# A change to a kernel

A Trainium2 kernel in raw Bass. Each change is traced through the code before it is run; then its result is given, and at the end why.

## The inputs

The reference program's inputs, by name, type and shape:

~~~text
x: float32 [16, 64, 512]
ctx_4096: float32 [16, 64, 512]
pos_BxS2: int32 [16, 64]
mask_BxSxS2_ik0: int32 [16, 64, 64]
mask_1x1xSxS2_ff0: float32 [1, 1, 64, 64]
g_xattn: float32 [2]
g_ffn: float32 [2]
L0_xattn_Wq: float32 [512, 4096]
L0_xattn_Wk: float32 [512, 1024]
L0_xattn_Wv: float32 [512, 1024]
L0_xattn_Wo: float32 [4096, 512]
L0_ffn_gate_w: float32 [16, 512]
L0_ffn_u: float32 [896, 512]
L0_ffn_g: float32 [896, 512]
L0_ffn_d: float32 [512, 896]
L1_xattn_Wq: float32 [4096, 512]
L1_xattn_Wk: float32 [1024, 512]
L1_xattn_Wv: float32 [1024, 512]
L1_xattn_Wo: float32 [512, 4096]
L1_xattn_q_norm_w: float32 [128]
L1_xattn_k_norm_w: float32 [128]
L1_ffn_A: float32 [4, 16, 512]
L1_ffn_B: float32 [4, 512, 16]
L1_ffn_Wr: float32 [4, 512]
~~~

## The kernel

This version passes the check below. Parts that the changes do not touch are left out, as marked.

~~~python
from contextlib import ExitStack
import concourse.bass as bass
import numpy as np
from concourse import mybir
P = 128
B, S, E = 16, 64, 512
T = B * S
NT = T // P
KC = E // P
H, G, D = 32, 8, 128
J = H // G
GB = 4
# ... lines 13 to 47 left out
def build(nc, x, ctx_t, pos, mask0, mask1, gate_in, wq0, wq1, wk0, wk1, wv0, wv1, wo0, wo1, up_t, rglu_t, down_t,
# ... lines 49 to 62 left out
    with stack:
# ... lines 64 to 161 left out
        for per_unit, names in ((1, "scored s_turned s_masked mx_part s_max s_shifted p_exp sm_part sm_all p_rec "
                                    "p_normed p_turned p_hi p_lo"),
                                (J, "q_done q_rot o_done o_hi o_lo y_done y_added")):
            for name in names.split():
# ... lines 166 to 553 left out
        def kv_dve(dve):
            c = kv
            half_d = D // 2
            def rotate_key(cb, n, i):
                half = i % 2
                tok = slice(half * HALF, (half + 1) * HALF)
                bank = kv_banks[i % 4]
                dve.wait_ge(c["tile"], NT * n + i + 1)
                if cb or i >= 2:
                    dve.wait_ge(c["k_staged0"], NT * cb + max(i - 1, 0))
                if cb and i < 2:
                    dve.wait_ge(c["k_t"], NT * cb)
                nc.vector.tensor_tensor(k_t1[:, i % 2, :], bank[:, :], cos_q[:, tok], ALU.mult).then_inc(c["k_cos"], 1)
                nc.vector.tensor_tensor(k_t2[0:half_d, i % 2, :], bank[half_d:D, :], sin_q[half_d:D, tok], ALU.mult).then_inc(c["k_cos"], 1)
                nc.vector.tensor_tensor(k_t2[half_d:D, i % 2, :], bank[0:half_d, :], sin_q[0:half_d, tok], ALU.mult).then_inc(c["k_read0"], 1)
            def normed_key(cb, n, i):
                dve.wait_ge(c["k_sq"], NT * cb + i + 1)
                nc.vector.tensor_reduce(k_ss[:, 0, :], k_sq[:, :].rearrange("p (g d) -> p g d", g=GB), AX, ALU.add).then_inc(c["k_ssq"], 1)
                dve.wait_ge(c["k_rms"], NT * cb + i + 1)
                nc.vector.reciprocal(k_ss[:, 2, :], k_ss[:, 1, :]).then_inc(c["k_rrms"], 1)
                dve.wait_ge(c["k_rrms"], NT * cb + i + 1)
                if i >= 2:
                    dve.wait_ge(c["k_t"], NT * cb + i - 1)
                else:
                    dve.wait_ge(c["k_staged0"], NT * (cb + 1))
                nc.vector.tensor_tensor(k_t1[:, i % 2, :].rearrange("p (g d) -> p g d", g=GB), kv_banks[i % 4].rearrange("p (g d) -> p g d", g=GB),
                                        wide(k_ss[:, 2, :], D), ALU.mult).then_inc(c["k_done1"], 1)
            for n in range(LATE):
                kind, lay, cb = BLOCKS[n]
                if n == 1:
                    dve.wait_ge(prep["tables"], 4)
                for i in range(NT):
                    if kind == "v":
                        kv_values_lo(dve, n, i)
                    elif lay == 0:
                        rotate_key(cb, n, i)
                    else:
                        normed_key(cb, n, i)
                    if n == 2:
                        ln_stat(dve, lns[0], i, lambda i: (prep["x"], 16))
                    if n == 2 and i == NT - 1:
                        dve.wait_ge(att[0]["mask_in"], 16)
                        nc.vector.tensor_scalar(offset0[:, :, :, :, :], mask_i[:, :, :, :, :], 0.0, MASKED, ALU.is_equal, ALU.mult).then_inc(att[0]["masks"], 1)
                    if n == 3 and i in (2, 5):
                        ln_rs(dve, lns[0], i // 5)
                        if i == 5:
                            ln_norm(dve, lns[0], 0)
                            ln_norm(dve, lns[0], 1)
                    if n == 4 and i < NT // 2:
                        if i + 1 < NT // 2:
                            ln_norm(dve, lns[0], 2 * i + 2)
                            ln_norm(dve, lns[0], 2 * i + 3)
                        ln_low(dve, lns[0], 2 * i)
                        ln_low(dve, lns[0], 2 * i + 1)
        def att_load_wq(sp, lay, g):
            sp.dma_start(wq_raw[:, :, :], WQ[lay][g]).then_inc(att[lay]["wq_in"], 16)
        def att_wq_high(act, lay, g, j):
            c = att[lay]
            act.wait_ge(*c("wq_in", 16 * (g + 1)))
            if not (isinstance(g, int) and g == 0):
                act.wait_ge(*c("q_done", 8 * g - J + j + 1))
            nc.scalar.activation(wq_hi[:, :, j * D:(j + 1) * D], wq_raw[:, :, j * D:(j + 1) * D], ACT.Copy).then_inc(c["wq_hi"], 1)
        def att_wq_low(pool, lay, g, j):
            c = att[lay]
            pool.wait_ge(*c("wq_hi", 4 * g + j + 1))
            nc.gpsimd.tensor_tensor(wq_lo[:, :, j * D:(j + 1) * D], wq_raw[:, :, j * D:(j + 1) * D],
                                    wq_hi[:, :, j * D:(j + 1) * D].bitcast(F32), ALU.subtract).then_inc(c["wq_lo"], 1)
        def att_wq_split(sp, lay, n):
            sp.wait_ge(*att[lay]("wq_hi", 4 * n))
            sp.wait_ge(*att[lay]("wq_lo", 4 * n))
        def first_scores(lay, g, h):
            return lay == 0 and isinstance(g, int) and (g, h) == (0, 1)
        def second_first_scores(lay, g, h):
            return lay == 1 and isinstance(g, int) and (g, h) == (0, 1)
        def last_step(lay, g, h):
            return lay == 1 and isinstance(g, int) and (g, h) == (G - 1, 1)
# ... lines 630 to 636 stand in the diff
            c = att[lay]
            if lay == 0:
                if isinstance(u, int) and u == 0:
                    eng.wait_ge(*c("masks", 1))
                eng.wait_ge(*c("s_turned", u + 1))
                sc = s_sb.rearrange("p (t j n) -> p t j n", t=PAIRS, j=J)
                m = offset0[:, h, :, :, :].rearrange("p t a k -> p t (a k)").unsqueeze(2).to_broadcast([P, PAIRS, J, S])
            else:
                eng.wait_ge(*c("s_scaled", u + 1))
                sc = s_sb.rearrange("p (n k) -> p n k", k=S)
                m = mask1_sb.rearrange("p a k -> p (a k)").unsqueeze(1).to_broadcast([P, PAIRS * J, S])
            eng.tensor_tensor(sc, sc, m, ALU.add).then_inc(c["s_masked"], 1)
        def att_shift(eng, lay, u):
            c = att[lay]
            eng.wait_ge(*c("s_max", u + 1))
            sc = s_sb.rearrange("p (n k) -> p n k", k=QB)
            eng.tensor_tensor(sc, sc, wide(mx_c[:, :], QB), ALU.subtract).then_inc(c["s_shifted"], 1)
        def att_normalise(eng, lay, u):
            c = att[lay]
            eng.wait_ge(*c("p_rec", u + 1))
            pr = p_sb.rearrange("p (n k) -> p n k", k=QB)
            eng.tensor_tensor(pr, pr, wide(p_rec[:, :], QB), ALU.mult).then_inc(c["p_normed"], 1)
        def att_probs_low(eng, lay, u):
            c = att[lay]
            eng.wait_ge(*c("p_hi", u + 1))
            eng.tensor_tensor(p_lo[:, :], pT[:, :], p_hi[:, :].bitcast(F32), ALU.subtract).then_inc(c["p_lo"], 1)
        def att_sync(sp, lay):
            c = att[lay]
            def load_wo(g):
                sp.dma_start(wo_raw[:, :, :], WO[lay][g]).then_inc(c["wo_in"], 16)
            def load_k(g, h):
                sp.dma_start(kT[:, h, :], kT_dram[lay, g, :, h * HALF:(h + 1) * HALF]).then_inc(c[f"k_in{h}"], 16)
            def load_v(g):
                sp.dma_start(v_hi[:, :, :].bitcast(F32), v_hi_dram[lay, g].rearrange("p (i d) -> p i d", d=D)).then_inc(c["v_in"], 16)
                sp.dma_start(v_lo[:, :, :].bitcast(F32), v_lo_dram[lay, g].rearrange("p (i d) -> p i d", d=D)).then_inc(c["v_in"], 16)
            def wo_split(n):
                sp.wait_ge(*c("wo_hi", 4 * n))
                sp.wait_ge(*c("wo_lo", 4 * n))
            if lay == 0:
                sp.wait_ge(kv["k_spilled"], 16 * KEY_SPILLS[4])
            else:
                sp.wait_ge(moe["u_done"], 2 * NT)
            load_k(0, 0)
            load_k(0, 1)
            if lay == 0:
                for part in LATE_PARTS:
                    kv_sync_late(sp, part)
                sp.wait_ge(kv["v_spilled"], 16 * 2 * GB * LATE_VALUES)
                sp.wait_ge(kv["tile"], NT * len(BLOCKS))
                load_v(0)
                sp.wait_ge(kv["v_late"], LATE_SPILLS)
            if lay:
                sp.dma_start(mask1_sb[:, :, :], mask1).then_inc(c["mask_in"], 16)
                sp.dma_start(qk_in[:, :], qk_norm).then_inc(c["qk_in"], 16)
            load_wo(0)
            if lay == 0:
                moe_load_g(sp)
            else:
                load_v(0)
                sp.wait_ge(moe["down"], NT)
                lora_load(sp)
            if lay:
                att_wq_split(sp, lay, 1)
                att_load_wq(sp, lay, 1)
            sp.wait_ge(*c("scored", 1))
            load_k(1, 0)
            att_wq_split(sp, lay, 2)
            att_load_wq(sp, lay, 2)
            def steady(g, wq, k):
                wo_split(g)
                load_wo(g)
                sp.wait_ge(*c("scored", 2 * g))
                load_k(g, 1)
                if k:
                    sp.wait_ge(*c("scored", 2 * g + 1))
                    load_k(g + 1, 0)
# ... lines 713 to 744 left out
        def att_pe(pe, lay, beside):
# ... lines 746 to 787 left out
            def values(u, h, g):
                pe.wait_ge(*c("p_hi", u + 1))
                pe.wait_ge(*c("p_lo", u + 1))
                pe.wait_ge(*c("v_in", 32 * (g + 1)))
                closing = isinstance(u, int) and u >= 2 * G - 2
                if isinstance(u, int) and u == 0:
                    if lay == 0:
                        pe.wait_ge(kv["v_lo"], 2 * NT * NB)
                    else:
                        pe.wait_ge(lora["a_mean"], 1)
                elif not closing:
                    pe.wait_ge(*c("y_added", 4 * u))
                for half in range(2):
                    if closing:
                        pe.wait_ge(*c("y_added", 4 * u - 2 + half if u < 2 * G - 1 else 4 * u - 3 + 2 * half))
                    for tt in range(2):
                        t = 2 * half + tt
                        cols = slice(t * JS, (t + 1) * JS)
                        for n, (v_part, p_part) in enumerate(((v_hi, p_hi), (v_hi, p_lo), (v_lo, p_hi))):
                            for par in range(2):
                                rows = slice(par * S, (par + 1) * S)
                                last = nc.tensor.matmul(ps_b[2 * half + par][:, tt * JS:(tt + 1) * JS], v_part[rows, h * PAIRS + t, :],
                                                        p_part[rows, cols], start=n == 0, stop=n == 2)
                                if tt == 1 and n == 2:
                                    last.then_inc(c["o_done"], 1)
            def project_out(u, h, g, t):
                if t % 2 == 0:
                    pe.wait_ge(*c("o_hi", 4 * u + t + 2))
                    pe.wait_ge(*c("o_lo", 4 * u + t + 2))
                if t == 0 and h == 0:
                    pe.wait_ge(*c("wo_hi", 4 * g + 4))
                    pe.wait_ge(*c("wo_lo", 4 * g + 4))
                for j in range(J):
                    hi, lo = wo_parts(lay, g, j)
                    last = three(out_bank(u, t)[:, :], o_hi[:, t, j, :], o_lo[:, t, j, :], hi, lo, j == 0, j == J - 1)
                last.then_inc(c["y_done"], 1)
            def step(g, h, do_project, do_score, do_finish, next_wq):
                us, up = 2 * g + h - 1, 2 * g + h - 2
                if before_closing(lay, g, h):
                    return
                if lay == 0 and isinstance(g, int) and (g, h) == (0, 0):
                    kv_late_tile(pe, 0)
                    kv_late_tile(pe, 1)
                    kv_keys_t(pe, NB - 1, NT - 1)
                    project(0, 0, 0)
                    project(0, 0, 1)
                    kv_late_tile(pe, 2)
                    project(0, 0, 2)
                    project(0, 0, 3)
                    kv_late_tile(pe, 3)
                    kv_late_tile(pe, 4)
                    return
                if first_scores(lay, g, h):
                    score(0, 0, 0)
                    project(0, 1, 0)
                    kv_late_tile(pe, 5)
                    project(0, 1, 1)
                    kv_late_tile(pe, 6)
                    kv_late_tile(pe, 7)
                    project(0, 1, 2)
                    project(0, 1, 3)
                    return
                if lay == 0 and isinstance(g, int) and (g, h) == (1, 0):
                    project(1, 0, 0)
                    project(1, 0, 1)
                    score(1, 1, 0)
                    values(0, 0, 0)
                    project(1, 0, 2)
                    project(1, 0, 3)
                    for t in range(PAIRS):
                        project_out(0, 0, 0, t)
                    return
                if second_first_scores(lay, g, h):
                    lora_mean_pe(pe, True)
                if do_score and lay:
                    if not (isinstance(g, int) and (g, h) == (1, 0)):
                        square_sums(us, 1 - h)
                    score(us, 1 - h, g if h else g - 1)
                    if do_finish and values_ahead(lay, g, h):
                        values(up, h, g - 1)
                at_first = lay and isinstance(g, int) and (g, h) == (0, 0)
                if do_project:
# ... lines 870 to 875 stand in the diff
                    project(g, h, 1)
                    if at_first:
                        ln_turn(pe, lns[2], PAIRS)
                        ln_turn(pe, lns[2], PAIRS + 1)
                    project(g, h, 2)
                    if at_first:
                        ln_turn(pe, lns[2], PAIRS + 2)
                        ln_turn(pe, lns[2], PAIRS + 3)
                if do_finish and not values_ahead(lay, g, h):
                    values(up, h, g - 1)
                if do_project:
                    project(g, h, 3)
                for t in range(PAIRS):
                    if second_first_scores(lay, g, h) and t == 1:
                        lora_mean_pe(pe, False)
                        square_sums(us + 1, 1)
                    if do_finish:
                        project_out(up, h, g - 1, t)
            if lay == 0:
                pe.wait_ge(*lns[0]("lo", NT))
            else:
                pe.wait_ge(*lns[2]("lo", PAIRS))
            att_steps(pe, step)
            last = 2 * G - 1
            if lay:
                square_sums(last - 1, 0)
                score(last - 1, 0, G - 1)
                project(G - 1, 1, 0)
            else:
                project(G - 1, 1, 0)
                score(last - 1, 0, G - 1)
            project(G - 1, 1, 1)
            project(G - 1, 1, 2)
            values(last - 2, 1, G - 2)
            project(G - 1, 1, 3)
            project_out(last - 2, 1, G - 2, 0)
            if lay:
                square_sums(last, 1)
                score(last, 1, G - 1)
                project_out(last - 2, 1, G - 2, 1)
            else:
                project_out(last - 2, 1, G - 2, 1)
                score(last, 1, G - 1)
            project_out(last - 2, 1, G - 2, 2)
            for n in range(2):
                if n and lay:
                    lora_turn(pe, 0)
                values(last - 1 + n, n, G - 1)
                project_out(last - 2 + n, 1 - n, G - 2 + n, PAIRS - 1)
                for t in range(PAIRS if n else PAIRS - 1):
                    project_out(last - 1 + n, n, G - 1, t)
                    for i in LN_BESIDE[t] if n and lay == 0 else ():
                        ln_turn(pe, lns[1], i)
                    beside(n, t)
        def att_act(act, lay, beside):
            c = att[lay]
            def wo_high(g, j):
                act.wait_ge(*c("wo_in", 16 * (g + 1)))
                if not (isinstance(g, int) and g in (0, G - 1)):
                    act.wait_ge(*c("y_done", 8 * g))
                nc.scalar.activation(wo_parts(lay, g, j)[0], wo_raw[:, j, :], ACT.Copy).then_inc(c["wo_hi"], 1)
            def queries(u, h, j):
                act.wait_ge(*c("q_done", 4 * u + j + 1))
                if j == 0 and not (isinstance(u, int) and u == 0):
                    act.wait_ge(*c("ssq", u))
                bank = query_bank(lay, h, j)
                nc.scalar.activation(q_sq[:, j, :], bank[:, :], ACT.Square).then_inc(c["q_sq"], 1)
                nc.scalar.activation(qT[:, h, j, :], bank[:, :], ACT.Copy, scale=qk_w[:, 0:1]).then_inc(c["q_rot"], 1)
            def norms(u):
                act.wait_ge(*c("ssq_all", u + 1))
                if not (isinstance(u, int) and u == 0):
                    act.wait_ge(*c("s_scaled", u))
                nc.scalar.activation(r_q[:, :], r_s[:, :], ACT.Ln, bias=eps_rms[:, 0:1]).then_inc(c["r_ln"], 1)
                act.wait_ge(*c("r_ln", u + 1))
                nc.scalar.activation(r_q[:, :], r_q[:, :], ACT.Exp, bias=zero_b[:, 0:1], scale=-0.5).then_inc(c["r_q"], 1)
            def last_sums(u):
                act.wait_ge(*c("ssq_t", u + 1))
                sums_of = r_t.rearrange("p (n q) -> p n q", q=QB)
                for k in range(4):
                    for qh in range(2):
                        src = 2 * (k // 2) + qh
                        last = nc.scalar.activation(r_s[k * QB:(k + 1) * QB, qh * NQ // 2:(qh + 1) * NQ // 2],
                                                    sums_of[src * QB:(src + 1) * QB, :, 0], ACT.Copy)
                last.then_inc(c["ssq_all"], 1)
            def exponentials(u):
                act.wait_ge(*c("s_shifted", u + 1))
                nc.scalar.activation(p_sb[:, :], s_sb[:, :], ACT.Exp, bias=zero_b[:, 0:1],
                                     scale=1.0 if lay else Q_SCALE).then_inc(c["p_exp"], 1)
            def probs_high(u):
                act.wait_ge(*c("p_turned", u + 1))
                if not (isinstance(u, int) and u == 0):
                    act.wait_ge(*c("o_done", 4 * u))
                nc.scalar.activation(p_hi[:, :], pT[:, :], ACT.Copy).then_inc(c["p_hi"], 1)
            def out_high(u, n):
                half, par = divmod(n, 2)
                act.wait_ge(*c("o_done", 4 * u + n + 1))
                if isinstance(u, int) and u >= 2 * G - 2 and n == 2:
                    act.wait_ge(*c("y_done", 4 * u))
                nc.scalar.activation(o_hi[:, 2 * half:2 * half + 2, :, par * S:(par + 1) * S],
                                     ps_b[n].rearrange("p (t j q) -> p t j q", t=2, j=J), ACT.Copy).then_inc(c["o_hi"], 1)
            def output_copy(u, t):
                if t == 0:
                    act.wait_ge(*c("wo_lo", 4 * G))
                act.wait_ge(*c("y_done", 4 * u + t + 1))
                nc.scalar.activation(wo_raw[:, t, :], ps_b[t][:, :], ACT.Copy, scale=gates[:, 0:1]).then_inc(c["y_added"], 1)
            def step(g, h, do_project, do_score, do_finish, next_wq):
                uq, us, up = 2 * g + h, 2 * g + h - 1, 2 * g + h - 2
                if lay == 0 and isinstance(g, int) and (g, h) == (0, 0):
                    kv_values_hi(act, LATE, 0)
                    kv_values_hi(act, LATE, 1)
                    kv_stage_keys(act, NB - 1, NT - 1)
                    kv_values_hi(act, LATE, 2)
                    kv_values_hi(act, LATE, 3)
                    kv_values_hi(act, LATE, 4)
                    act.wait_ge(prep["gates_in"], 16)
                    nc.scalar.activation(gates[:, :], gates_in[:, :], ACT.Tanh, bias=zero_b[:, 0:1]).then_inc(prep["gates"], 1)
                    return
                if first_scores(lay, g, h):
                    kv_values_hi(act, LATE, 5)
                    exponentials(0)
                    att_wq_high(act, 0, 1, 0)
                    kv_values_hi(act, LATE, 6)
                    att_wq_high(act, 0, 1, 1)
                    kv_values_hi(act, LATE, 7)
                    att_wq_high(act, 0, 1, 2)
                    att_wq_high(act, 0, 1, 3)
                    probs_high(0)
                    for j in range(J):
                        wo_high(0, j)
                    return
                if do_finish and h == 0 and not (isinstance(g, int) and g == 1):
                    for j in range(J):
                        wo_high(g - 1, j)
                query_ahead = do_score and do_project and lay and h == 0 and not (isinstance(g, int) and g == 1)
                if query_ahead:
                    queries(uq, 0, 0)
                if do_score and lay:
                    norms(us)
# ... lines 1014 to 1020 stand in the diff
                            exponentials(us)
                    if do_project and lay:
                        if not (query_ahead and j == 0) and not (isinstance(g, int) and (g, h, j) == (1, 0, 0)):
                            queries(uq, h, j)
                        if isinstance(g, int) and (g, h) == (0, 0):
                            wo_high(0, j)
                        if isinstance(g, int) and (g, h) == (0, 0) and j in (1, 2):
                            ln_high(act, lns[2], PAIRS + 2 * j - 2)
                            ln_high(act, lns[2], PAIRS + 2 * j - 1)
                    if next_wq and j < 3:
                        att_wq_high(act, lay, g + 1, j)
                if do_score and not (before_closing(lay, g, h) or second_first_scores(lay, g, h)):
                    exponentials(us)
                if last_group(g, h):
                    for j in range(J):
                        wo_high(G - 1, j)
                if next_wq:
                    att_wq_high(act, lay, g + 1, 3)
                if last_step(lay, g, h):
                    last_sums(us + 1)
                    norms(us + 1)
                if lay == 0 and before_closing(lay, g, h):
                    output_copy(up, 0)
                    output_copy(up, 1)
                if do_score:
                    probs_high(us)
                if lay == 0 and before_closing(lay, g, h):
                    output_copy(up, 2)
                if second_first_scores(lay, g, h):
                    lora_mean_act(act)
                    queries(uq + 1, 0, 0)
            if lay:
                nc.scalar.preload_act_table_set("natural_log_exp_and_others")
                act.wait_ge(*c("qk_w", 1))
            att_steps(act, step)
            last = 2 * G - 1
            out_high(last - 1, 0)
            out_high(last - 1, 1)
            exponentials(last)
            out_high(last - 1, 2)
            out_high(last - 1, 3)
            beside(0, -1)
            probs_high(last)
            if lay == 0:
                nc.scalar.preload_act_table_set("sqrt_and_others")
            else:
                lora_x_act(act, 0)
            for n in range(4):
                out_high(last, n)
            beside(1, -1)
            if lay:
                return
            ln_sd(act, lns[1], 0)
            for t in range(PAIRS):
                for i in LN_BESIDE[t]:
                    ln_high(act, lns[1], i)
                beside(1, t)
        def att_pool(pool, lay):
            c = att[lay]
            def wo_low(g, j):
                pool.wait_ge(*c("wo_hi", 4 * g + j + 1))
                hi, lo = wo_parts(lay, g, j)
                nc.gpsimd.tensor_tensor(lo, wo_raw[:, j, :], hi.bitcast(F32), ALU.subtract).then_inc(c["wo_lo"], 1)
            def rotate(u, h, j):
                pool.wait_ge(*c("q_read", 4 * u + j + 1))
                if isinstance(u, int) and (u, j) == (0, 0):
                    pool.wait_ge(kv["k_spilled"], 16 * KEY_SPILLS[4])
                nc.gpsimd.tensor_tensor(qT[:, h, j, :], q_t1[:, j % 2, :], q_t2[:, j % 2, :], ALU.add).then_inc(c["q_rot"], 1)
            def step(g, h, do_project, do_score, do_finish, next_wq):
                uq, us = 2 * g + h, 2 * g + h - 1
                def added(j):
                    if do_project and lay == 0:
                        rotate(uq, h, j)
                def split(wo, wq):
                    for j in wo if do_finish and h == 0 and not (isinstance(g, int) and g == 1) else ():
                        wo_low(g - 1, j)
                    for j in wq if next_wq else ():
                        att_wq_low(pool, lay, g + 1, j)
                if first_scores(lay, g, h):
                    att_shift(pool, lay, us)
                    added(0)
                    split((), (0,))
                    att_normalise(pool, lay, us)
                    added(1)
                    split((), (1,))
                    added(2)
                    split((), (2,))
                    added(3)
                    split((), (3,))
                    return
                if second_first_scores(lay, g, h):
                    for j in range(J):
                        att_wq_low(pool, lay, 1, j)
                    lora_center(pool)
                    return
                if lay and isinstance(g, int) and (g, h) == (0, 0):
                    for j in range(J):
                        wo_low(0, j)
                    return
                if lay == 0 and isinstance(g, int) and (g, h) == (1, 0):
                    added(0)
                    for j in range(J):
                        wo_low(0, j)
                    added(1)
                    added(2)
                    att_shift(pool, lay, us)
                    added(3)
                    att_normalise(pool, lay, us)
                    att_probs_low(pool, lay, us)
                    return
                if before_closing(lay, g, h):
                    wo_low(G - 1, 2)
                    wo_low(G - 1, 3)
                split((0, 1), ())
                added(0)
                split((2,), (0,))
# ... lines 1137 to 1148 stand in the diff
                if do_score:
                    att_normalise(pool, lay, us)
                split((), (3,))
                if last_group(g, h):
                    wo_low(G - 1, 0)
                    wo_low(G - 1, 1)
                if do_score and lay == 0 and not before_closing(lay, g, h):
                    att_probs_low(pool, lay, us)
            if lay:
                pool.wait_ge(*c("mask_in", 16))
            att_steps(pool, step)
            if lay:
                lora_pool(pool)
            else:
                for t in range(PAIRS - 1):
                    pool.wait_ge(*c("y_added", 4 * (2 * G - 3) + t + 1))
                    nc.gpsimd.tensor_tensor(x_sb[:, PAIRS + t, :], x_sb[:, PAIRS + t, :], wo_raw[:, t, :], ALU.add).then_inc(c["x_part"], 1)
                pool.wait_ge(*c("p_lo", 2 * G))
        def att_dve(dve, lay, beside):
            c = att[lay]
            def rotate(u, h, j):
                n = 4 * u + j
                dve.wait_ge(*c("q_done", n + 1))
                if not (isinstance(u, int) and n < 2):
                    dve.wait_ge(*c("q_rot", n - 1))
                elif n == 0:
                    dve.wait_ge(kv["k_t"], NT * NB)
                tok = slice(h * HALF, (h + 1) * HALF)
                half = D // 2
                nc.vector.tensor_tensor(q_t1[:, j % 2, :], ps_q[j % 2][:, :], cos_q[:, tok], ALU.mult).then_inc(c["q_cos"], 1)
                nc.vector.tensor_tensor(q_t2[0:half, j % 2, :], ps_q[j % 2][half:D, :], sin_q[half:D, tok], ALU.mult).then_inc(c["q_cos"], 1)
                nc.vector.tensor_tensor(q_t2[half:D, j % 2, :], ps_q[j % 2][0:half, :], sin_q[0:half, tok], ALU.mult).then_inc(c["q_read"], 1)
            def turn_scores(u, h):
                dve.wait_ge(*c("scored", u + 1))
                nc.vector.transpose(s_sb[:, :], ps_s[:, :]).then_inc(c["s_turned"], 1)
                if lay == 0 and not (isinstance(u, int) and u == 2 * G - 1):
                    att_mask(dve, lay, u, h)
            def turn_sums(u, h):
                dve.wait_ge(*c("ssq", u + 1))
                nc.vector.transpose(r_t[:, :], sums_bank(h)[:, :]).then_inc(c["ssq_t"], 1)
                if isinstance(u, int) and u == 2 * G - 1:
                    return
                dve.wait_ge(*c("ssq_t", u + 1))
                if not (isinstance(u, int) and u == 0):
                    dve.wait_ge(*c("r_ln", u))
                sums_of = r_t.rearrange("p (n q) -> p n q", q=QB)
                for k in range(4):
                    for qh in range(2):
                        src = 2 * (k // 2) + qh
                        last = nc.vector.tensor_copy(r_s[k * QB:(k + 1) * QB, qh * NQ // 2:(qh + 1) * NQ // 2],
                                                     sums_of[src * QB:(src + 1) * QB, :, 0])
                last.then_inc(c["ssq_all"], 1)
            def scale_scores(u):
                dve.wait_ge(*c("r_q", u + 1))
                dve.wait_ge(*c("s_turned", u + 1))
                sc = s_sb.rearrange("p (n a k) -> p n a k", a=2, k=QB)
                factors = r_q.rearrange("p (a n) -> p n a", a=2).unsqueeze(3).to_broadcast([P, NQ // 2, 2, QB])
                nc.vector.tensor_tensor(sc, sc, factors, ALU.mult).then_inc(c["s_scaled"], 1)
            def with_other(dst, src, op):
                for k in range(4):
                    own, other = slice(k * QB, (k + 1) * QB), slice((k ^ 1) * QB, ((k ^ 1) + 1) * QB)
                    last = nc.vector.tensor_tensor(dst[own, :], src[own, :], src[other, :], op)
                return last
            def maxima(u):
                dve.wait_ge(*c("s_masked", u + 1))
                nc.vector.tensor_reduce(mx_a[:, :], s_sb.rearrange("p (n k) -> p n k", k=QB), AX, ALU.max).then_inc(c["mx_part"], 1)
                dve.wait_ge(*c("mx_part", u + 1))
                with_other(mx_c, mx_a, ALU.max).then_inc(c["s_max"], 1)
            def sums(u):
                dve.wait_ge(*c("p_exp", u + 1))
                nc.vector.tensor_reduce(sm_a[:, :], p_sb.rearrange("p (n k) -> p n k", k=QB), AX, ALU.add).then_inc(c["sm_part"], 1)
                dve.wait_ge(*c("sm_part", u + 1))
                with_other(sm_c, sm_a, ALU.add).then_inc(c["sm_all"], 1)
                dve.wait_ge(*c("sm_all", u + 1))
                nc.vector.reciprocal(p_rec[:, :], sm_c[:, :]).then_inc(c["p_rec"], 1)
            def turn_probs(u):
                dve.wait_ge(*c("p_normed", u + 1))
# ... lines 1226 to 1238 left out
                    dve.wait_ge(*c("y_added", 4 * u if not (isinstance(u, int) and u == 2 * G - 2) else 4 * u - 4))
                i = h * PAIRS + t
                if lay == 0 and isinstance(u, int) and u == 2 * G - 1 and t < PAIRS - 1:
                    dve.wait_ge(c["x_part"], t + 1)
                nc.vector.scalar_tensor_tensor(x_sb[:, i, :], out_bank(u, t)[:, :], gates[:, lay:lay + 1], x_sb[:, i, :],
                                               ALU.mult, ALU.add).then_inc(c["y_added"], 1)
            def step(g, h, do_project, do_score, do_finish, next_wq):
                uq, us, up = 2 * g + h, 2 * g + h - 1, 2 * g + h - 2
                if before_closing(lay, g, h):
                    return
                def rotated(j):
                    if do_project and lay == 0:
                        rotate(uq, h, j)
                def end(t):
                    if do_finish:
                        add_output(up, h, t)
                if first_scores(lay, g, h):
                    turn_scores(us, 1 - h)
                    maxima(us)
                    rotated(0)
                    kv_values_lo(dve, LATE, 5)
                    sums(us)
                    rotated(1)
                    kv_values_lo(dve, LATE, 6)
                    kv_values_lo(dve, LATE, 7)
                    rotated(2)
                    rotated(3)
                    turn_probs(us)
                    return
                if second_first_scores(lay, g, h):
                    turn_sums(us, 1 - h)
                    turn_scores(us, 1 - h)
                    scale_scores(us)
                    dve.wait_ge(*c("mask_in", 16))
                    att_mask(dve, lay, us, 1 - h)
                    maxima(us)
                    att_shift(dve, lay, us)
                    sums(us)
                    att_normalise(dve, lay, us)
                    turn_probs(us)
                    turn_sums(us + 1, h)
                    att_probs_low(dve, lay, us)
                    return
                if lay == 0 and isinstance(g, int) and (g, h) == (0, 0):
                    kv_values_lo(dve, LATE, 0)
                    kv_values_lo(dve, LATE, 1)
                    rotated(0)
                    rotated(1)
                    kv_values_lo(dve, LATE, 2)
                    rotated(2)
                    rotated(3)
                    kv_values_lo(dve, LATE, 3)
                    kv_values_lo(dve, LATE, 4)
                    return
                if lay == 0 and isinstance(g, int) and (g, h) == (1, 0):
                    rotated(0)
                    att_probs_low(dve, lay, up)
                    rotated(1)
                    turn_scores(us, 1 - h)
                    out_low(up, 0)
                    out_low(up, 1)
                    maxima(us)
                    rotated(2)
                    out_low(up, 2)
                    out_low(up, 3)
                    rotated(3)
                    end(0)
                    sums(us)
                    end(1)
                    end(2)
                    turn_probs(us)
                    end(3)
                    return
                rotated(0)
                if do_score:
                    if lay and not (isinstance(g, int) and (g, h) == (1, 0)):
                        turn_sums(us, 1 - h)
# ... lines 1316 to 1328 stand in the diff
                rotated(3)
                end(0)
                if do_score:
                    sums(us)
                end(1)
                end(2)
                if do_score:
                    turn_probs(us)
                end(3)
                if do_score and lay:
                    att_probs_low(dve, lay, us)
            if lay:
                dve.wait_ge(*c("qk_in", 16))
                nc.vector.tensor_tensor(qk_w[:, :], qk_in[:, 0:1], qk_in[:, 1:2], ALU.mult).then_inc(c["qk_w"], 1)
                ln_stat(dve, lns[2], NT - 1, lambda i: (moe["x_added"], i + 1))
                ln_rs(dve, lns[2], 1)
                ln_second(dve, lns[2])
            att_steps(dve, step)
            last, ln = 2 * G - 1, lns[2 * lay + 1]
            added = lambda i: c("y_added", 2 * (G - 1) * PAIRS + i + 1)
            if lay:
                turn_sums(last - 1, 0)
                turn_scores(last - 1, 0)
                scale_scores(last - 1)
            else:
                rotate(last, 1, 0)
                turn_scores(last - 1, 0)
                rotate(last, 1, 1)
            maxima(last - 1)
            out_low(last - 2, 0)
            out_low(last - 2, 1)
            if lay == 0:
                rotate(last, 1, 2)
                rotate(last, 1, 3)
                sums(last - 1)
            out_low(last - 2, 2)
            out_low(last - 2, 3)
            if lay:
                sums(last - 1)
            if lay:
                add_output(last - 2, 1, 0)
                turn_sums(last, 1)
            turn_probs(last - 1)
            turn_scores(last, 1)
            if lay:
                scale_scores(last)
            att_probs_low(dve, lay, last - 1)
            if lay:
                add_output(last - 2, 1, 1)
                att_mask(dve, lay, last, 1)
                add_output(last - 2, 1, 2)
            else:
                att_mask(dve, lay, last, 1)
            maxima(last)
            att_shift(dve, lay, last)
            out_low(last - 1, 0)
            out_low(last - 1, 1)
            sums(last)
            out_low(last - 1, 2)
            out_low(last - 1, 3)
            att_normalise(dve, lay, last)
            turn_probs(last)
            add_output(last - 1, 0, 0)
            add_output(last - 1, 0, 1)
            att_probs_low(dve, lay, last)
            add_output(last - 2, 1, 3)
            add_output(last - 1, 0, 2)
            ln_stat(dve, ln, 0, added)
            ln_stat(dve, ln, 1, added)
            out_low(last, 0)
            out_low(last, 1)
            ln_stat(dve, ln, 2, added)
            add_output(last - 1, 0, 3)
            ln_stat(dve, ln, 3, added)
            out_low(last, 2)
            out_low(last, 3)
# ... lines 1405 to 1474 left out
        def moe_pe(pe):
            c = moe
            def up(i, r, half, between=None):
# ... lines 1478 to 1518 left out
            def tile(i, r):
                up(i, r, 0)
                hidden_t(i - 1)
                up(i, r, 1)
# ... lines 1523 to 1527 left out
            up(0, 0, 0)
            turns(PAIRS)
            up(0, 0, 1)
            turns(PAIRS + 2)
            up(1, 1, 0)
            hidden_t(0)
            up(1, 1, 1)
# ... lines 1535 to 1539 left out
            up(NT - 1, 1, 0)
# ... lines 1541 to 1548 left out
            up(NT - 1, 1, 1, first_turns)
# ... lines 1550 to 1770 left out
        def lora_beside_pe(h, t):
            for what in LORA_BESIDE[t] if h else ():
                kind, i = what.split()
# ... lines 1774 to 1999 left out
~~~

## The check

Each version is built for the chip and then run in the instruction-level simulator with its race detector on. The run must end, and the outputs must be finite and agree with the reference within bounds. A version can fail by a data race, a semaphore race, a deadlock, NaN or inf, wrong values, a read of memory that it has not written, or a refusal by the build. The simulator fills memory that was never written with NaN and refuses most reads of bytes that still belong to an earlier tile.

## Change 1, to the kernel above

~~~diff
--- before.py
+++ after.py
@@ -630,7 +630,7 @@
         def last_group(g, h):
             return isinstance(g, int) and (g, h) == (G - 1, 0)
         def values_ahead(lay, g, h):
-            return lay == 1 and not (isinstance(g, int) and ((g, h) == (1, 0) or g == 0))
+            return not (isinstance(g, int) and ((g, h) == (1, 0) or g == 0))
         def before_closing(lay, g, h):
             return isinstance(g, int) and (g, h) == (G - 1, 1)
         def att_mask(eng, lay, u, h):
@@ -870,6 +870,8 @@
                     project(g, h, 0)
                 if do_score and lay == 0:
                     score(us, 1 - h, g if h else g - 1)
+                    if do_finish:
+                        values(up, h, g - 1)
                     if do_finish and values_ahead(lay, g, h):
                         values(up, h, g - 1)
                 if do_project:
@@ -1014,7 +1016,7 @@
                 for j in range(J):
                     if second_first_scores(lay, g, h) and j == 2:
                         exponentials(us)
-                    if j == (2 if values_ahead(lay, g, h) and not before_closing(lay, g, h) else 3) and do_finish:
+                    if j == (1 + lay if values_ahead(lay, g, h) and not before_closing(lay, g, h) else 3) and do_finish:
                         for n in range(4):
                             out_high(up, n)
                         if before_closing(lay, g, h):
@@ -1137,12 +1139,12 @@
                 if do_score and lay:
                     att_mask(pool, lay, us, 1 - h)
                 added(1)
-                if before_closing(lay, g, h):
+                split((3,), ())
+                if before_closing(lay, g, h) or lay == 0 and do_score:
                     att_shift(pool, lay, us)
-                split((3,), ())
                 added(2)
                 split((), (1,))
-                if do_score and not before_closing(lay, g, h):
+                if lay and do_score and not before_closing(lay, g, h):
                     att_shift(pool, lay, us)
                 added(3)
                 split((), (2,))
@@ -1316,13 +1318,13 @@
                     turn_scores(us, 1 - h)
                     if lay:
                         scale_scores(us)
-                rotated(1)
-                rotated(2)
                 if do_finish:
                     out_low(up, 0)
                     out_low(up, 1)
+                rotated(1)
                 if do_score:
                     maxima(us)
+                rotated(2)
                 if do_finish:
                     out_low(up, 2)
                     out_low(up, 3)
~~~

### Trace

1. Hunks in order.
- `values_ahead`: drops `lay == 1`, so layer 0 also gets True except for g == 0 and (1, 0). Used on PE and ACT.
- PE `step`, layer 0 branch: adds `if do_finish: values(up, h, g - 1)` in front of the guarded `values`. Touches ps_b[0..3], semaphore `o_done`, p_hi, p_lo, v_hi, v_lo.
- ACT `step`: the layer 0 `out_high` group moves from j == 3 to j == 1 where `values_ahead` holds and `before_closing` does not (o_hi, `o_done`, `o_hi`).
- Pool `step`: `split((3,), ())` moves ahead of the shift; the layer 0 `att_shift` moves before `added(2)` (s_sb, mx_c).
- DVE `step`: `out_low` 0 and 1 move before `rotated(1)`, and `rotated(2)` moves after `maxima`.

2. How many times does PE now run `values` in a layer 0 step? (0,0), (0,1) and (1,0) return early, and (G-1,1) returns through `before_closing`. The first general step is (1,1): us = 2, up = 1, with a unit to finish. After `score(2, 0, 1)` the added line runs `values(1, 1, 0)`. Next comes `if do_finish and values_ahead(lay, g, h):`. The function is now `not (isinstance(g, int) and ((g, h) == (1, 0) or g == 0))`, True for (1,1), so `values(1, 1, 0)` runs again. The later `not values_ahead` call is skipped. Two calls, not one.

3. Counts on `o_done`. Each call increments once per half and par, at `tt == 1 and n == 2`: four increments. After `values(0, 0, 0)` in (1,0) the value is 4. The first call for unit 1 takes it to 8, the second to 12. Consumers still assume four per unit: `act.wait_ge(*c("o_done", 4 * u + n + 1))` for u = 1 asks for 5, 6, 7, 8, all met by the first call.

4. Could the second call be held until ACT has read the banks? Its waits are `p_hi` >= 2, `p_lo` >= 2, `v_in` >= 32 and, as u = 1 is neither 0 nor closing, `y_added` >= 4. The first call has just passed every one of them with the same arguments. Between the two calls stands no wait on `o_hi`; the `o_hi` wait is in `project_out`, after both.

5. Following the bank accesses: the second call's first matmul has `start=n == 0` into `ps_b[0][:, 0:JS]`. Meanwhile ACT's `out_high(1, 0)`, released at `o_done` = 5 by the first call, reads all of `ps_b[0]`. Nothing orders that read before the rewrite, nor the rewrite before the read. The same holds for banks 1 to 3. The Trainium skill's PSUM page says a TensorE write and a ScalarE read of one bank and quadrant at once raise a collision and are not arbitrated. PE's own program order orders its two writes, but not the ACT read. Identical values do not remove the conflict.

6. Middle trip: at (2,0), up = 2, the two calls raise `o_done` from 12 to 20, while `out_high(2, n)` asks for 9 to 12. Those thresholds are reached even before unit 2 is computed, so the read may come ahead of its producer too. `probs_high(u)` waits `4 * u`, likewise met early, so p_hi can be rewritten while PE reads it. The surplus stays until the closing units, which still run `values` once each.

7. Does the reordering deadlock before this? At (1,1) DVE does `rotated(0)`, `turn_scores(2, 0)`, then `out_low(1, 0)`, whose body is left out and which presumably needs ACT's `out_high`. ACT at j == 0 may run `att_wq_high(0, 2, 0)`, which needs `q_done` 13, given by `project(1, 1, 0)`, placed ahead of `score` on PE. Then at j == 1 `out_high` needs `values`, which precedes `project(1, 1, 1)`. No printed wait there depends on `rotated(1)`. The chain ends.

8. Pool: `att_shift` needs `s_max` from `maxima(2)`, which DVE issues after `rotated(1)` and before `rotated(2)`. Pool has issued `added(0)` and `added(1)` by then, whose inputs come from `rotated(0)` and `rotated(1)`, and at (1,1) also `att_wq_low(pool, 0, 2, 0)`, which needs ACT's `att_wq_high(0, 2, 0)`. This closes by DVE's order. At (G-1,1) the epilogue's `maxima(last - 1)` serves the shift.

9. Other outcomes: surplus increments all come from PE and all waits are at-least waits, so no printed wait stalls; they pass too soon. `att_steps` is not printed, so whether the counts are rebased in a loop is not settled, but (1,1) fails already under either layout.

10. Forecast: the reorderings on ACT, Pool and DVE hold on the printed lines. The doubled `values` in layer 0 does not: from (1,1) on, PE rewrites ps_b while ACT's copy of the same banks is unordered with it. A data race with a PSUM bank conflict is expected first; stale values would only follow later.

Verdict before the run: it fails with a data race (chance of passing: 3 in 100).

### Result

The version failed with a data race.

~~~text
PsumBankConflict: PSUM bank conflict (core 0): Activation READ(ps_b0) and the earlier PE WRITE(ps_b0) both use PSUM bank 4, partitions 0-31, and nothing orders them: the earlier instruction is PE instruction #1172 and engine Activation is only synchronized with PE instructions through #1152.
Prior Instruction I-3604 :  PE Matmult out=[dt.float32@ps_b0_set+256:[[512, 128], [1, 256]]] in=[dt.float32r@p_hi_set+256:[[1024, 64], [1, 256]], dt.float32r@v_hi_set+640:[[1024, 64], [1, 128]]] start_tensor_calc=True stop_tensor_calc=False tile_size=(64, 128) tile_position=(0, 0) 
Current Instruction I-1352 : ACT Activation wait:S[att_o_done]>=5 out=[dt.float32r@o_hi_set:[[2048, 128], [128, 8], [1, 64]]] in=[dt.float32@ps_b0_set:[[512, 128], [1, 512]], 0, 1, 0] func=ActivationFunctionType.Copy  update:S[att_o_hi]++1
~~~

## Trying a fix

Step 5 found this fault. ACT's `att_o_done`>=5 read of `ps_b0` is covered through PE #1152; #1172, 20 matmuls later, is the second `values(1, 1, 0)` at `t` 1, `par` 0. The unguarded call must go; the guarded one supplies four increments per unit.

~~~diff
--- before.py
+++ after.py
@@ -871,6 +871,4 @@
                 if do_score and lay == 0:
                     score(us, 1 - h, g if h else g - 1)
-                    if do_finish:
-                        values(up, h, g - 1)
                     if do_finish and values_ahead(lay, g, h):
                         values(up, h, g - 1)
~~~

With one `values` call per unit, `o_done` stays at four per unit, and the next write of `ps_b` waits for `y_added` at `4 * u`. The new risk is the reordered layer 0 step, which the first fault hid. DVE now reaches `out_low` before `rotated(1)`, but PE runs `values` before `project(g, h, 1)`, so the printed waits close. The left-out body of `out_low` and the loop counts are the remaining doubt, a small one. Chance of passing: 93 in 100.

The patched version passed the check.

The patched version passed, which confirms that removing the unguarded call is enough in the simulator; it was not run on a chip. The patch cures the fault and gives up none of the reordering, though no run tested a moved hunk alone. The `y_added` wait at `4 * u`, named before this run, is that of the next `values` call, not of every next write of `ps_b`: for unit `2 * G - 3` in layer 0, `output_copy` reads the output of `project_out` from `ps_b[t]`, so `project_out` writes those banks first, behind its wait on `o_hi`. The count `4 * u` fits the middle units: unit 0 has no `y_added` wait, and closing units use `4 * u - 2 + half` or `4 * u - 3 + 2 * half`. What was said about `out_low` rested on a left-out body.

## Why change 1 failed

Two engines that use one PSUM bank in the same 32-partition quadrant need an order between them: that is the rule of the message. Before the change, layer 0 had one `values` call per unit, and the next unit's call followed `project_out`'s wait on `o_hi`. The Trainium skill's PSUM page says a TensorE write meeting a ScalarE read in one bank and quadrant raises `PSUM_COLLISION` and mostly spoils the read, so a chip is exposed too (not run).

The trace in hindsight. The forecast was right, and steps 2 to 5 decided it. One claim, in step 6, is false: that `p_hi` can be rewritten while PE reads it. The `o_done` wait of `probs_high(us)` is indeed met early, but `probs_high(us)` also waits on `p_turned`. On DVE `turn_probs(us)` follows `rotated(3)`, which waits for the `q_done` of `project(g, h, 3)`, and PE issues that after both calls of `values`, so `p_hi` is not rewritten under them. For banks 1 to 3 the conflict in step 5 was not shown by a run, and neither was the early release at (2, 0) in step 6. Step 7 rested on the left-out body of `out_low` ("presumably"), and step 9 left `att_steps` open. The patched version keeps the moved `out_high`, `out_low` and `att_shift`, so its pass settles for the simulator that those moves together neither deadlock nor race.

To carry over. When a guard is widened so that a guarded call now runs, check that no unguarded copy of the call stands beside it, and recount the increments per unit against the consumers' thresholds.
